# Residual attention scaled by a SiLU gate from a quantized feed-forward network

A Trainium2 kernel in raw Bass, and a series of changes to it. Each change is traced through the code, then its result is given.

The kernel walks the rows in sets of four 128-row groups and then group by group. In the first phase the Vector engine normalises rows, the Tensor engine forms the shared query projection and the `fc1` and `fc2` products in PSUM pairs PA to PD, and the Scalar and Vector engines turn them into hidden values and a gate. In the second phase the Tensor engine computes `scores` from three rotating key and query stacks, the Scalar engine writes exponentials into a three-slot `ring`, and `weigh` accumulates each group into one of two PSUM banks of PD. The Vector engine normalises and adds the projection bias, the Pool engine multiplies by the gate and adds the reloaded rows, and the Sync engine moves stacks, shifts and outputs. Each engine runs its own queue, and semaphore counts order every shared buffer.

## The inputs

The reference program's inputs, by name, type and shape:

~~~text
L0_attn_x: float32 [2, 2048, 256]
L0_attn_wq: float32 [256, 256]
L0_attn_bq: float32 [256]
L0_attn_wu: float32 [256, 256]
L0_attn_bu: float32 [256]
L0_ffn_ln_gamma: float32 [256]
L0_ffn_ln_beta: float32 [256]
L0_ffn_fc1_q: int32 [256, 1024]
L0_ffn_fc1_scales: float32 [2, 1024]
L0_ffn_fc1_bias: float32 [1024]
L0_ffn_fc2_q: int32 [1024, 256]
L0_ffn_fc2_scales: float32 [8, 256]
L0_ffn_fc2_bias: float32 [256]
~~~

## The kernel

This version passes the check below. Parts that the changes do not touch are left out, as marked.

~~~python
import concourse.bass as bass
from concourse import mybir
from contextlib import ExitStack
COMMON_MAX_LIMIT = 60.0
def attention_times_ffn_gate(
    nc: bass.Bass,
    x: bass.AP,
    wqT: bass.AP,
    bq: bass.AP,
    wuT: bass.AP,
    bu: bass.AP,
    ln_gamma: bass.AP,
    ln_beta: bass.AP,
    fc1_q: bass.AP,
    fc1_scales: bass.AP,
    fc1_bias: bass.AP,
    fc2_q: bass.AP,
    fc2_scales: bass.AP,
    fc2_bias: bass.AP,
    out: bass.AP,
    qT_scratch: bass.AP,
    shift_scratch: bass.AP,
):
# ... lines 24 to 26 left out
    ALU = mybir.AluOpType
    ACT = mybir.ActivationFunctionType
    AX = mybir.AxisListType
    P = 128
    ROWS, EMB = x.shape
    HD = 16
    CH = EMB // HD
    GROUPS = ROWS // P
    TOK = P * CH
    GPS = 4
    SETS = GROUPS // GPS
    SR = GPS * P
    EH = EMB // P
    F = fc1_q.shape[1]
    FC = F // P
    FB = EMB
    EPS = 1e-5
    SCALE = float(EMB) ** -0.5
    LN_STEPS = 30
    NB = 3
    QT = 512
    QS = TOK // QT
    VW = 32
    STACK_DMAS = 6
    GEN_DMAS = 5
# ... lines 52 to 59 left out
    with ctx:
        def sb(name, shape, dt=fp32):
            return ctx.enter_context(nc.sbuf_tensor(name, shape, dt))
        def sem(name):
            return ctx.enter_context(nc.semaphore(name))
# ... lines 65 to 69 left out
        with ExitStack() as ffn:
            w1_hi = ffn.enter_context(nc.sbuf_tensor("w1_hi", [P, EH, F], f32r))
            w1_lo = ffn.enter_context(nc.sbuf_tensor("w1_lo", [P, EH, F], f32r))
            hT_hi = ffn.enter_context(nc.sbuf_tensor("hT_hi", [P, EH * SR], f32r))
            hT_lo = ffn.enter_context(nc.sbuf_tensor("hT_lo", [P, EH * SR], f32r))
            y_more = ffn.enter_context(nc.sbuf_tensor("y_more", [P, 4, SR], fp32))
        keys += [sb(f"keys{b}", [P, TOK], f32r) for b in range(1, NB)]
        queries += [sb(f"queries{b}", [P, TOK], f32r) for b in range(1, NB)]
        with ExitStack() as ffn:
            y_part = ffn.enter_context(nc.sbuf_tensor("y_part", [P, SR], fp32))
            y_sum = ffn.enter_context(nc.sbuf_tensor("y_sum", [P, SR], fp32))
        values = [sb(f"values{b}", [P, CH, VW]) for b in range(NB)]
        w2 = sb("w2", [P, FC, EMB])
        wq_sb = sb("wq_sb", [P, EH, EMB])
        wu_sb = sb("wu_sb", [P, EH, EMB])
        bq_b = sb("bq_b", [P, EMB])
        bu_b = sb("bu_b", [P, EMB])
        b2_b = sb("b2_b", [P, EMB])
        b1_c = sb("b1_c", [P, FC])
        s1_c = sb("s1_c", [P, FC, EH])
# ... lines 90 to 124 left out
        attnT = hT[:, 0:EH * P].rearrange("p (h n) -> p h n", h=EH)
        s_sb = [xn[:, 0, :], xn[:, 1, :]]
        res = [xn[:, 2, :], xn[:, 3, :]]
        rden = hn[:, 0, 0:CH].rearrange("p (c q) -> p c q", c=CH // QS)
        neg = hn[:, 2:4, :].rearrange("p a b -> p (a b)")
        neg_hi = qT_hi[:, 0, :, :].rearrange("p a b -> p (a b)")
        neg_lo = qT_lo[:, 0, :, :].rearrange("p a b -> p (a b)")
        PA, PB, PC, PD = [ctx.enter_context(nc.psum_tensor(f"pair{i}", [P, 2 * QT], fp32)) for i in range(4)]
        score_ps = [PA, PB, PC]
        fc1_ps = [PC, PB, PC, PB, PC, PB, PC, PC]
        acc_ps = [PD[:, 0:QT], PD[:, QT:2 * QT]]
        x_loaded = sem("x_loaded")
        small_loaded = sem("small_loaded")
        columns_loaded = sem("columns_loaded")
        w1_loaded = sem("w1_loaded")
        w2_loaded = sem("w2_loaded")
        wu_loaded = sem("wu_loaded")
        w1_ready = sem("w1_ready")
        w2_ready = sem("w2_ready")
# ... lines 144 to 203 left out
        def after(eng, s, count):
            if not isinstance(count, int) or count > 0:
                eng.wait_ge(s, count)
        def all_sets(eng, step):
            step(0, 0, True, False)
            with eng.Fori(0, (SETS - 2) // 2) as i:
                step(i * 2 + 1, 1, False, False)
                step(i * 2 + 2, 0, False, False)
            step(SETS - 1, 1, False, True)
        def all_groups(eng, step):
            step(0, 0, True, False)
            with eng.Fori(0, (GROUPS - 2) // 6) as i:
                for u in range(6):
                    step(i * 6 + (u + 1), (u + 1) % 6, False, False)
            step(GROUPS - 1, (GROUPS - 1) % 6, False, True)
        block = ctx.enter_context(nc.Block())
        @block.sync
        def _(sp):
            def load_x(s):
                after(sp, xn_ready, s)
                sp.dma_start(x_in[:, :, :], x_set[s]).then_inc(x_loaded, 16)
            def save_qT(s):
                sp.wait_ge(qT_hi_ready, s + 1)
                for h in range(EH):
                    sp.dma_start(qT_w[s, h, 0], qT_hi[:, h, :, :].bitcast(fp32)).then_inc(qT_saved, 16)
                sp.wait_ge(qT_lo_ready, s + 1)
                for h in range(EH):
                    sp.dma_start(qT_w[s, h, 1], qT_lo[:, h, :, :].bitcast(fp32)).then_inc(qT_saved, 16)
            def load_stack(g, b, s_done):
                sp.dma_start(keys[b][0:32, :].bitcast(fp32).rearrange("p (h n) -> p h n", h=EH), qT_r[g]).then_inc(s_done, 16)
                sp.dma_start(keys[b][32:64, :].bitcast(fp32).rearrange("p (h n) -> p h n", h=EH), qT_r[g]).then_inc(s_done, 16)
                sp.dma_start(queries[b][0:32, :].bitcast(fp32).rearrange("p (h n) -> p h n", h=EH), qT_r[g]).then_inc(s_done, 16)
                sp.dma_start(queries[b][32:48, :].bitcast(fp32).rearrange("p (h n) -> p h n", h=EH), qT_r[g, 16:32]).then_inc(s_done, 16)
                sp.dma_start(queries[b][48:64, :].bitcast(fp32).rearrange("p (h n) -> p h n", h=EH), qT_r[g, 0:16]).then_inc(s_done, 16)
            def first_phase(s, odd, first, last):
                if not last:
                    load_x(s + 1)
                save_qT(s)
# ... lines 242 to 245 left out
            sp.dma_start(wq_sb[:, :, :], wqT.rearrange("(k p) n -> p k n", p=P)).then_inc(small_loaded, 16)
            sp.dma_start(st2.rearrange("p (k n) -> p k n", k=FC), fc2_q.rearrange("(k p) n -> p k n", p=P)).then_inc(w2_loaded, 16)
            for k in range(FC):
                sp.dma_start(st2s[:, k * EMB:(k + 1) * EMB], fc2_scales[k:k + 1, :].to_broadcast([P, EMB])).then_inc(w2_loaded, 16)
            sp.dma_start(bu_b[:, :], bu[None, :].to_broadcast([P, EMB])).then_inc(wu_loaded, 16)
            sp.dma_start(wu_sb[:, :, :], wuT.rearrange("(k p) n -> p k n", p=P)).then_inc(wu_loaded, 16)
            all_sets(sp, first_phase)
            sp.wait_ge(qT_saved, SETS * 2 * EH * 16)
            sp.wait_ge(consts_ready, 1)
            sp.wait_ge(flag_ready, 1)
            wide = sp.value_load(flag[0:1, 0:1])
            with sp.If(wide):
                load_stack(0, 0, gen_loaded)
                with sp.Fori(1, GROUPS) as g:
                    sp.wait_ge(gen_scored, g * (2 * CH))
                    load_stack(g, 0, gen_loaded)
                sp.wait_ge(gen_scored, GROUPS * 2 * CH)
            load_stack(0, 0, stack_loaded[0])
            sp.wait_ge(late_consts, 2)
            for g in range(1, NB):
                load_stack(g, g, stack_loaded[g])
            sp.wait_ge(neg_ready, 2)
            sp.dma_start(sh_w[0], neg_hi.bitcast(fp32).rearrange("p (b r) -> p b r", b=4)).then_inc(shift_saved, 16)
            sp.dma_start(sh_w[1], neg_lo.bitcast(fp32).rearrange("p (b r) -> p b r", b=4)).then_inc(shift_saved, 16)
            sp.wait_ge(shift_saved, 32)
            for g in range(NB):
                sp.dma_start(queries[g][64:66, :].bitcast(fp32), sh_r[g]).then_inc(stack_loaded[g], 16)
            sp.wait_ge(xn_ready, SETS)
            def attention(g, u, first, last):
                sp.dma_start(x_re[u % 2], x_grp[g]).then_inc(x_reloaded[u % 2], 16)
                if not last:
                    sp.wait_ge(scored, (g + 1) * (2 * CH))
                    load_stack(g + NB, u % NB, stack_loaded[u % NB])
                    sp.dma_start(queries[u % NB][64:66, :].bitcast(fp32), sh_r[g + NB]).then_inc(stack_loaded[u % NB], 16)
                if not first:
                    sp.wait_ge(res_ready, g)
                    sp.dma_start(out_grp[g - 1], res[(u + 1) % 2]).then_inc(stored[(u + 1) % 2], 16)
            def attention_all():
                attention(0, 0, True, False)
                with sp.Fori(0, (GROUPS - 2) // 6 - 1) as i:
                    for u in range(6):
                        attention(i * 6 + (u + 1), (u + 1) % 6, False, False)
                for g in range(GROUPS - 7, GROUPS):
                    attention(g, g % 6, False, g + NB >= GROUPS)
# ... lines 290 to 295 left out
        def _(pool):
            pool.dma_start(b1_c[:, :], fc1_bias).then_inc(columns_loaded, 16)
            pool.dma_start(s1_c[:, :, :], fc1_scales).then_inc(columns_loaded, 16)
            pool.dma_start(gamma_c[:, :], ln_gamma).then_inc(columns_loaded, 16)
            pool.dma_start(beta_c[:, :], ln_beta).then_inc(columns_loaded, 16)
# ... lines 301 to 305 left out
            def seed_gate(s):
                after(pool, xn_ready, s + 1)
                pool.tensor_tensor(gate[:, bass.ds(s * (GPS * EMB), GPS * EMB)].rearrange("p (g e) -> p g e", g=GPS),
                                   xn[:, :, :], b2_b[:, :].unsqueeze(1).to_broadcast([P, GPS, EMB]),
                                   ALU.add).then_inc(gate_seeded, 1)
            def first_phase(s, odd, first, last):
                after(pool, q_tile_ready, s + 1)
                after(pool, norm2_ready, s)
                pool.tensor_tensor(q_sq[:, :], q_tile[:, :, :].rearrange("p g e -> p (g e)"),
                                   q_tile[:, :, :].rearrange("p g e -> p (g e)"), ALU.mult).then_inc(q_sq_ready, 1)
                if first:
                    pool.wait_ge(w1_ready, 1)
                    pool.wait_ge(w2_ready, 1)
                pool.tensor_copy(q_rows[:, bass.ds(s * (GPS * EMB), GPS * EMB)],
                                 q_tile[:, :, :].rearrange("p g e -> p (g e)")).then_inc(q_rows_saved, 1)
                if not last:
                    seed_gate(s + 1)
# ... lines 323 to 328 left out
            pool.wait_ge(w_step, 4)
            pool.wait_ge(w2_loaded, 16 * (1 + FC))
            pool.tensor_tensor(w2[:, :, :].rearrange("p k n -> p (k n)"), w2[:, :, :].rearrange("p k n -> p (k n)"),
                               st2s, ALU.mult).then_inc(w2_ready, 1)
            pool.memset(keys[0][:, :].bitcast(fp32), 0.0)
            pool.memset(queries[0][:, :].bitcast(fp32), 0.0)
            pool.memset(nmax[:, :], 0.0).then_inc(pool_step, 1)
            pool.wait_ge(pool_step, 4)
            pool.memset(keys[0][64:66, :].bitcast(fp32), 1.0).then_inc(consts_ready, 1)
            pool.wait_ge(consts_ready, 1)
            all_sets(pool, first_phase)
            def build_values(g, b):
                after(pool, pv_done, (g - (NB - 1)) * CH)
                pool.tensor_copy(values[b][:, :, 0:HD].rearrange("p (h c) d -> p h c d", h=EH),
                                 q_rows[:, bass.ds(g * EMB, EMB)].rearrange("p (h d c) -> p h c d", h=EH, d=HD))\
                    .then_inc(values_ready, 1)
            def finish(g, b, n):
                pool.wait_ge(s_ready, n)
                after(pool, stored[b], (g - b) * 8)
                pool.tensor_tensor(res[b], s_sb[b], gate[:, bass.ds(g * EMB, EMB)], ALU.mult).then_inc(gated, 1)
                pool.wait_ge(gated, n + 1)
                pool.wait_ge(x_reloaded[b], (g - b) * 8 + 16)
                pool.tensor_tensor(res[b], res[b], x_re[b], ALU.add).then_inc(res_ready, 1)
            pool.wait_ge(y_ready, SETS * FC)
            pool.wait_ge(fc2_in_psum, SETS - 1)
            pool.wait_ge(q_rows_saved, SETS)
            pool.wait_ge(gate_seeded, SETS)
            for b in range(1, NB):
                pool.memset(keys[b][:, :].bitcast(fp32), 0.0)
                last = pool.memset(queries[b][:, :].bitcast(fp32), 0.0)
            for b in range(NB):
                last = pool.memset(values[b][:, :, :], 0.0)
            last.then_inc(late_consts, 1)
            pool.wait_ge(late_consts, 1)
            for b in range(NB):
                last = pool.memset(values[b][:, :, HD:HD + 1], 1.0)
            last.then_inc(pool_step, 1)
            pool.wait_ge(pool_step, 5)
            for b in range(1, NB):
                last = pool.memset(keys[b][64:66, :].bitcast(fp32), 1.0)
            last.then_inc(late_consts, 1)
            pool.wait_ge(late_consts, 2)
            pool.wait_ge(hn_ready, SETS)
            pool.wait_ge(q_rows_saved, SETS)
            build_values(0, 0)
            build_values(1, 1)
            pool.wait_ge(gate_ready, SETS)
            pool.sem_inc(gated, 1)
            def steady(g, u, first, last):
                if not last:
                    if not (isinstance(g, int) and g + 2 >= GROUPS):
                        build_values(g + 2, (u + 2) % NB)
                if not first:
                    finish(g - 1, (u + 1) % 2, g)
# ... lines 383 to 391 left out
        def _(act):
            def turn_xn(s):
                act.wait_ge(xnT_in_psum, s + 1)
                act.activation(xnT[:, :], PA[:, :], ACT.Copy).then_inc(xnT_ready, 1)
            def round_h(s):
                act.wait_ge(hT_ready, s + 1)
                after(act, fc1_in_psum, s * FC)
                act.activation(hT_hi[:, :], hT[:, :], ACT.Copy).then_inc(hT_hi_ready, 1)
            def silu_gate(s):
                act.wait_ge(z_added, s + 1)
                part = gate[:, bass.ds(s * (GPS * EMB), GPS * EMB)]
                act.activation(part, part, ACT.Silu).then_inc(gate_ready, 1)
            def first_phase(s, odd, first, last):
                for f in range(FC):
                    act.wait_ge(fc1_in_psum, s * FC + (f + 1))
                    act.activation(y_part[:, :], fc1_ps[f][:, 0:SR], ACT.Identity, bias=b1_c[:, f:f + 1],
                                   scale=s1_c[:, f, 0:1]).then_inc(y_part_ready, 1)
                    act.wait_ge(y_sum_ready, s * FC + (f + 1))
                    if f == 0 and not first:
                        after(act, fc2_in_psum, s - 1 if isinstance(s, int) else 0)
                    act.activation(yT[odd][f], y_sum[:, :], ACT.Silu).then_inc(y_ready, 1)
                    if f == 0:
                        act.wait_ge(qT_in_psum, s + 1)
                        after(act, qT_saved, s * (2 * EH * 16))
                        act.activation(qT_hi[:, :, :, :].rearrange("p h g r -> p (h g r)"), PB[:, :], ACT.Copy)\
                            .then_inc(qT_hi_ready, 1)
                    if f == 5 and not last:
                        turn_xn(s + 1)
                if not last:
                    round_h(s + 1)
                if not first:
                    silu_gate(s - 1)
            flat_hi, flat_lo = (w[:, :, :].rearrange("p k n -> p (k n)") for w in (w1_hi, w1_lo))
            act.wait_ge(w1_loaded, 16)
            act.activation(st1f, st1, ACT.Copy, bias=-128.0).then_inc(w_step, 1)
            act.wait_ge(w_step, 1)
            act.activation(flat_hi, st1f, ACT.Copy).then_inc(w_step, 1)
            turn_xn(0)
# ... lines 430 to 432 left out
            round_h(0)
            act.wait_ge(w2_loaded, 16 * (1 + FC))
            act.wait_ge(w_step, 3)
            act.activation(w2[:, :, :].rearrange("p k n -> p (k n)"), st2, ACT.Copy, bias=-128.0).then_inc(w_step, 1)
            act.wait_ge(small_loaded, 48)
            act.wait_ge(columns_loaded, 64)
            all_sets(act, first_phase)
            silu_gate(SETS - 1)
            def attention(g, u, first, last):
                for c in range(CH):
                    for h in range(2):
                        half = (u * CH + c) * 2 + h
                        act.wait_ge(scored, g * (2 * CH) + (2 * c + h + 1))
                        if h == 0:
                            after(act, pv_done, g * CH + (c - (NB - 1)))
                        at = ((u * CH + c) % NB) * QS * QT + h * 2 * QT
                        act.activation(ring[:, at:at + 2 * QT], score_ps[half % NB][:, :], ACT.Exp,
                                       scale=SCALE).then_inc(exped, 1)
            act.wait_ge(fc2_in_psum, SETS)
            all_groups(act, attention)
        @block.vector
        def _(dve):
            def layer_norm(s):
                step = [0]
                def link(ins):
                    step[0] += 1
                    ins.then_inc(ln_step, 1)
                    dve.wait_ge(ln_step, s * LN_STEPS + step[0])
# ... lines 461 to 497 left out
            def turn_h(s):
                dve.wait_ge(hT_in_psum, s + 1)
                for h in range(EH):
                    last = dve.tensor_scalar(hT[:, h * SR:(h + 1) * SR], PB[:, h * SR:(h + 1) * SR],
                                             gamma_c[:, h:h + 1], beta_c[:, h:h + 1], ALU.mult, ALU.add)
                last.then_inc(hT_ready, 1)
            def split_h(s):
                dve.wait_ge(hT_hi_ready, s + 1)
                dve.wait_ge(hT_ready, s + 1)
                dve.tensor_tensor(hT_lo[:, :], hT[:, :], hT_hi[:, :].bitcast(fp32), ALU.subtract)\
                    .then_inc(hT_lo_ready, 1)
            def hidden(s, f):
                dve.wait_ge(y_part_ready, s * FC + (f + 1))
                dve.scalar_tensor_tensor(out=y_sum[:, :], in0=fc1_ps[f][:, SR:2 * SR], scalar=s1_c[:, f, 1:2],
                                         in1=y_part[:, :], op0=ALU.mult, op1=ALU.add).then_inc(y_sum_ready, 1)
            def add_z(s):
                dve.wait_ge(fc2_in_psum, s + 1)
                dve.wait_ge(gate_seeded, s + 1)
                part = gate[:, bass.ds(s * (GPS * EMB), GPS * EMB)]
                dve.scalar_tensor_tensor(out=part, in0=PD[:, :], scalar=0.5, in1=part, op0=ALU.mult, op1=ALU.add)\
                    .then_inc(z_added, 1)
            def find_shift(part):
                if part == 0:
                    dve.wait_ge(norm2_ready, SETS)
                    dve.wait_ge(pool_step, 4)
                    dve.tensor_reduce(nmax[:, :], norm2[:, :], AX.X, ALU.max).then_inc(shift_step, 1)
                elif part == 1:
                    dve.wait_ge(shift_pe, 1)
                    dve.tensor_reduce(top[:, :], PA[0:1, 0:P], AX.X, ALU.max).then_inc(shift_step, 1)
                    dve.wait_ge(shift_step, 2)
                    dve.tensor_scalar(flag[:, :], top[:, :], COMMON_MAX_LIMIT / SCALE, None, ALU.is_gt).then_inc(flag_ready, 1)
                elif part == 2:
                    dve.wait_ge(shift_pe, 2)
                    dve.tensor_copy(nmax[:, :], PA[:, QT:QT + 1]).then_inc(shift_step, 1)
                    dve.wait_ge(shift_step, 3)
                    dve.tensor_scalar(shift[:, :], norm2[:, :], nmax[:, 0:1], None, ALU.max).then_inc(shift_step, 1)
                    dve.wait_ge(flag_ready, 1)
                    wide = dve.value_load(flag[0:1, 0:1])
                    with dve.If(wide):
                        dve.wait_ge(norm2_ready, SETS)
                        dve.wait_ge(shift_step, 4)
                        dve.memset(q_sq[:, :], 0.0).then_inc(gen_reduced, 1)
                        dve.wait_ge(gen_reduced, 1)
                        with dve.Fori(0, GROUPS) as g:
                            for c in range(CH):
                                for h in range(2):
                                    dve.wait_ge(gen_scored, g * (2 * CH) + (2 * c + h + 1))
                                    dve.tensor_reduce(q_sq[:, bass.ds(g * (2 * CH) + (2 * c + h), 1)],
                                                      PA[:, :], AX.X, ALU.max).then_inc(gen_reduced, 1)
                        dve.wait_ge(gen_reduced, GROUPS * 2 * CH + 1)
                        dve.tensor_reduce(shift[:, :], q_sq[:, :].rearrange("p (t h) -> p t h", h=2), AX.X, ALU.max)\
                            .then_inc(shift_step, 1)
                        dve.wait_ge(shift_step, 5)
                    dve.wait_ge(shift_step, 4)
                    dve.tensor_copy(nmax[:, :], shift[:, 0:1]).then_inc(shift_ready, 1)
                else:
                    dve.wait_ge(shift_pe, 3)
                    dve.wait_ge(qT_saved, SETS * 2 * EH * 16)
                    dve.tensor_scalar(neg, PA[:, 0:QT], -1.0, None, ALU.mult).then_inc(neg_ready, 1)
                    dve.tensor_scalar(neg_hi, PA[:, 0:QT], -1.0, None, ALU.mult).then_inc(shift_ready, 1)
                    dve.wait_ge(neg_ready, 1)
                    dve.wait_ge(shift_ready, 2)
                    dve.tensor_tensor(neg_lo, neg, neg_hi.bitcast(fp32), ALU.subtract).then_inc(neg_ready, 1)
            def first_phase(s, odd, first, last):
                norm = None if last else layer_norm(s + 1)
                if first:
                    dve.wait_ge(low_in_psum, 1)
                    dve.tensor_reduce(low_top[:, :], PC[0:1, 0:P], AX.X, ALU.max).then_inc(low_top_ready, 1)
                    dve.wait_ge(low_top_ready, 1)
                    dve.tensor_scalar(w_flag[:, :], low_top[:, :], 0.0, None, ALU.is_gt).then_inc(w_flag_ready, 1)
                dve.wait_ge(q_in_psum, s + 1)
                after(dve, q_sq_ready, s)
                after(dve, q_rows_saved, s)
                after(dve, qT_in_psum, s)
                dve.tensor_tensor(q_tile[:, :, :], PA[:, :].rearrange("p (g e) -> p g e", g=GPS),
                                  bq_b[:, :].unsqueeze(1).to_broadcast([P, GPS, EMB]), ALU.add)\
                    .then_inc(q_tile_ready, 1)
                hidden(s, 0)
                dve.wait_ge(qT_hi_ready, s + 1)
                after(dve, qT_saved, s * (2 * EH * 16))
                dve.tensor_tensor(qT_lo[:, :, :, :].rearrange("p h g r -> p (h g r)"), PB[:, :],
                                  qT_hi[:, :, :, :].rearrange("p h g r -> p (h g r)").bitcast(fp32),
                                  ALU.subtract).then_inc(qT_lo_ready, 1)
                for f in range(1, FC):
                    hidden(s, f)
                    if 1 <= f <= 6 and not last:
                        next(norm)
                    if f == (2 if last else 7):
                        dve.wait_ge(q_sq_ready, s + 1)
                        dve.tensor_reduce(norm2[:, bass.ds(s * (GPS * CH), GPS * CH)].rearrange("p (t c) -> p t c", c=CH // EH),
                                          q_sq[:, :].rearrange("p (t d c) -> p t c d", d=HD, c=CH // EH), AX.X, ALU.add)\
                            .then_inc(norm2_ready, 1)
                        if last:
                            find_shift(0)
                    if last and 4 <= f <= 6:
                        find_shift(f - 3)
                if not last:
                    for _ in norm:
                        raise AssertionError("a seventh part")
                    turn_h(s + 1)
                if not first:
                    add_z(s - 1)
                if not last:
                    split_h(s + 1)
            for _ in layer_norm(0):
                pass
            dve.wait_ge(small_loaded, 48)
            dve.wait_ge(columns_loaded, 64)
            dve.tensor_scalar(b2_b[:, :], b2_b[:, :], 0.5, None, ALU.mult).then_inc(b2_halved, 1)
            turn_h(0)
            split_h(0)
            all_sets(dve, first_phase)
            add_z(SETS - 1)
            def normalise(g, b, n):
                dve.wait_ge(pv_done, n * CH)
                dve.tensor_copy(acc_sb, acc_ps[b]).then_inc(acc_copied, 1)
                dve.wait_ge(acc_turned, n)
                turned = acc_ps[b].rearrange("p (c q m) -> p c q m", q=QS, m=VW)
                dve.reciprocal(rden, turned[:, :, :, HD]).then_inc(rden_ready, 1)
                dve.wait_ge(rden_ready, n)
                dve.tensor_tensor(attn[b].rearrange("p (q c d) -> p c q d", q=QS, d=HD), turned[:, :, :, 0:HD],
                                  rden.unsqueeze(3).to_broadcast([P, CH // QS, QS, HD]), ALU.mult)\
                    .then_inc(attn_ready, 1)
            def project(g, b, n):
                dve.wait_ge(attnT_in_psum, n)
                dve.tensor_copy(attnT.rearrange("p h n -> p (h n)"), acc_ps[b][:, 0:EH * P]).then_inc(attnT_ready, 1)
                dve.wait_ge(s_in_psum, n)
                dve.wait_ge(gated, n)
                dve.tensor_tensor(s_sb[b], acc_ps[b][:, 0:EMB], bu_b[:, :], ALU.add).then_inc(s_ready, 1)
            def attention(g, u, first, last):
                if not first:
                    normalise(g - 1, (u + 1) % 2, g)
                    project(g - 1, (u + 1) % 2, g)
            dve.wait_ge(wu_loaded, 32)
            dve.wait_ge(gate_seeded, SETS)
            all_groups(dve, attention)
            normalise(GROUPS - 1, (GROUPS - 1) % 2, GROUPS)
            project(GROUPS - 1, (GROUPS - 1) % 2, GROUPS)
        @block.tensor
        def _(pe):
            def turn_xn(s):
                pe.wait_ge(xn_ready, s + 1)
                after(pe, q_tile_ready, s)
                for h in range(EH):
                    for g in range(GPS):
                        mm = pe.transpose(PA[:, h * SR + g * P:h * SR + (g + 1) * P],
                                          xn[:, g, h * P:(h + 1) * P], ident[:, :])
                mm.then_inc(xnT_in_psum, 1)
            def turn_hn(s):
                pe.wait_ge(hn_ready, s + 1)
                after(pe, y_sum_ready, s * FC - 2)
                for h in range(EH):
                    for g in range(GPS):
                        mm = pe.transpose(PB[:, h * SR + g * P:h * SR + (g + 1) * P],
                                          hn[:, g, h * P:(h + 1) * P], ident[:, :])
                mm.then_inc(hT_in_psum, 1)
            def fc1(s, f, pieces):
                before = max([n for n in range(f) if fc1_ps[n] is fc1_ps[f]], default=-1)
                if before >= 0 or f == 0:
                    after(pe, y_sum_ready, s * FC + before + 1)
                else:
                    pe.wait_ge(qT_lo_ready, s + 1)
                for k in range(EH):
                    for n, (w, h) in enumerate(pieces):
                        mm = pe.matmul(fc1_ps[f][:, k * QT:(k + 1) * QT], w[:, k, f * P:(f + 1) * P],
                                       h[:, k * SR:(k + 1) * SR], start=(n == 0), stop=(n == len(pieces) - 1))
                mm.then_inc(fc1_in_psum, 1)
            def fc2(odd, half):
                g = half // 2
                for k in range(half % 2 * FC // 2, (half % 2 + 1) * FC // 2):
                    mm = pe.matmul(PD[:, g * FB:(g + 1) * FB], yT[odd][k][:, g * P:(g + 1) * P], w2[:, k, :],
                                   start=(k == 0), stop=(k == FC - 1))
                if half == 2 * GPS - 1:
                    mm.then_inc(fc2_in_psum, 1)
            def first_phase(s, odd, first, last):
                pe.wait_ge(xnT_ready, s + 1)
                for g in range(GPS):
                    for k in range(EH):
                        mm = pe.matmul(PA[:, g * FB:(g + 1) * FB], xnT[:, k * SR + g * P:k * SR + (g + 1) * P],
                                       wq_sb[:, k, :], start=(k == 0), stop=(k == EH - 1))
                mm.then_inc(q_in_psum, 1)
                pe.wait_ge(hT_lo_ready, s + 1)
                pe.wait_ge(hT_hi_ready, s + 1)
                if first:
                    pe.wait_ge(w_step, 3)
                    pe.transpose(PC[0:1, 0:P], low_max[:, :], ident[:, :]).then_inc(low_in_psum, 1)
                    pe.wait_ge(w_flag_ready, 1)
                    wide_w.append(pe.value_load(w_flag[0:1, 0:1]))
                with pe.If(wide_w[0]):
                    ffn(s, odd, first, last, [(w1_lo, hT_lo), (w1_lo, hT_hi), (w1_hi, hT_lo), (w1_hi, hT_hi)])
                with pe.Else():
                    ffn(s, odd, first, last, [(w1_hi, hT_lo), (w1_hi, hT_hi)])
# ... lines 690 to 711 left out
            def find_shift(part):
                if part == 0:
                    pe.wait_ge(shift_step, 1)
                    pe.wait_ge(q_tile_ready, SETS)
                    pe.transpose(PA[0:1, 0:P], nmax[:, 0:1], ident[:, :]).then_inc(shift_pe, 1)
                elif part == 1:
                    pe.wait_ge(shift_step, 2)
                    pe.matmul(PA[:, QT:QT + 1], ones_row[0:1, :], top[0:1, 0:1], start=True, stop=True)\
                        .then_inc(shift_pe, 1)
                else:
                    pe.wait_ge(flag_ready, 1)
                    wide = pe.value_load(flag[0:1, 0:1])
                    with pe.If(wide):
                        pe.wait_ge(qT_lo_ready, SETS)
                        pe.wait_ge(shift_step, 4)
                        with pe.Fori(0, GROUPS) as g:
                            pe.wait_ge(gen_loaded, g * (GEN_DMAS * 16) + GEN_DMAS * 16)
                            for c in range(CH):
                                for h in range(2):
                                    pe.wait_ge(gen_reduced, g * (2 * CH) + (2 * c + h + 1))
                                    for j in range(2):
                                        mm = pe.matmul(PA[:, j * QT:(j + 1) * QT], keys[0][:, c * P:(c + 1) * P],
                                                       queries[0][:, (2 * h + j) * QT:(2 * h + j + 1) * QT],
                                                       start=True, stop=True)
                                    mm.then_inc(gen_scored, 1)
                    pe.wait_ge(shift_ready, 1)
                    for b in range(4):
                        mm = pe.transpose(PA[:, b * P:(b + 1) * P], shift[:, b * P:(b + 1) * P], ident[:, :])
                    mm.then_inc(shift_pe, 1)
            wide_w = []
            pe.wait_ge(pool_step, 3)
# ... lines 743 to 746 left out
            all_sets(pe, first_phase)
            pe.wait_ge(y_ready, SETS * FC)
            pe.wait_ge(z_added, SETS - 1)
            for half in range(2 * GPS):
                fc2(1, half)
            def scores(g, u, c):
                if c == 0:
                    pe.wait_ge(stack_loaded[u % NB], stack_count(g, u % NB))
                for h in range(2):
                    half = (u * CH + c) * 2 + h
                    after(pe, exped, g * (2 * CH) + (2 * c + h - (NB - 1)))
                    for j in range(2):
                        q = 2 * h + j
                        mm = pe.matmul(score_ps[half % NB][:, j * QT:(j + 1) * QT], keys[u % NB][:, c * P:(c + 1) * P],
                                       queries[u % NB][:, q * QT:(q + 1) * QT], start=True, stop=True)
                    mm.then_inc(scored, 1)
            def stack_count(g, b):
                return (g - b) * (STACK_DMAS * 16 // NB) + STACK_DMAS * 16
            def weigh(g, u, c):
                if c == 0:
                    pe.wait_ge(values_ready, g + 1)
                pe.wait_ge(exped, g * (2 * CH) + (2 * c + 2))
                at = ((u * CH + c) % NB) * QS * QT
                for q in range(QS):
                    mm = pe.matmul(acc_ps[u % 2][q * VW:(q + 1) * VW, :], values[u % NB][:, c, :],
                                   ring[:, at + q * QT:at + (q + 1) * QT], start=(c == 0), stop=(c == CH - 1),
                                   skip_group_check=True)
                mm.then_inc(pv_done, 1)
            def turn_acc(b, n):
                pe.wait_ge(acc_copied, n)
                for c in range(QT // P):
                    mm = pe.transpose(acc_ps[b][:, c * P:(c + 1) * P], acc_sb[:, c * P:(c + 1) * P], ident[:, :])
                mm.then_inc(acc_turned, 1)
            def turn_attn(b, n):
                pe.wait_ge(attn_ready, n)
                for h in range(EH):
                    mm = pe.transpose(acc_ps[b][:, h * P:(h + 1) * P], attn[b][:, h * P:(h + 1) * P], ident[:, :])
                mm.then_inc(attnT_in_psum, 1)
            def project(b, n):
                pe.wait_ge(attnT_ready, n)
                for h in range(EH):
                    mm = pe.matmul(acc_ps[b][:, 0:EMB], attnT[:, h, :], wu_sb[:, h, :], start=(h == 0), stop=(h == EH - 1))
                mm.then_inc(s_in_psum, 1)
            def attention(g, u, first, last):
                for c in range(CH):
                    if c + 1 < CH:
                        scores(g, u, c + 1)
                    elif not last:
                        scores(g + 1, (u + 1) % 6, 0)
                    weigh(g, u, c)
                    if not first:
                        b = (u + 1) % 2
                        if c == 1:
                            turn_acc(b, g)
                        if c == 3:
                            turn_attn(b, g)
                        if c == 5:
                            project(b, g)
                        if c == CH - 1:
                            pe.wait_ge(s_ready, g)
            pe.wait_ge(shift_pe, 3)
            pe.wait_ge(y_sum_ready, SETS * FC)
            pe.wait_ge(z_added, SETS)
            pe.wait_ge(neg_ready, 2)
            pe.wait_ge(qT_lo_ready, SETS)
            pe.wait_ge(wu_loaded, 32)
            scores(0, 0, 0)
            all_groups(pe, attention)
            turn_acc((GROUPS - 1) % 2, GROUPS)
            turn_attn((GROUPS - 1) % 2, GROUPS)
            project((GROUPS - 1) % 2, GROUPS)
_INS = ["x", "wqT", "bq", "wuT", "bu", "ln_gamma", "ln_beta", "fc1_q", "fc1_scales", "fc1_bias",
        "fc2_q", "fc2_scales", "fc2_bias"]
def kernel(L0_attn_x, L0_attn_wq, L0_attn_bq, L0_attn_wu, L0_attn_bu, L0_ffn_ln_gamma, L0_ffn_ln_beta,
           L0_ffn_fc1_q, L0_ffn_fc1_scales, L0_ffn_fc1_bias, L0_ffn_fc2_q, L0_ffn_fc2_scales, L0_ffn_fc2_bias):
    import numpy as np
    import concourse.bacc as bacc
    from concourse import mybir as mb
    from concourse.bass_utils import run_bass_kernel_spmd as run
    def columns(a):
        return np.asarray(a).reshape(-1, 128).T
    def by_place(a):
        a = np.asarray(a)
        return a.reshape(a.shape[:-1] + (2, 8, 16)).swapaxes(-1, -2).reshape(a.shape)
# ... lines 831 to 837 left out
    for name, a in zip(_INS, arrays):
        a = np.ascontiguousarray(a)
        ins[f"in_{name}"] = a
        args.append(nc.dram_tensor(f"in_{name}", a.shape, mb.dt.from_np(a.dtype), kind="ExternalInput").ap())
    args.append(nc.dram_tensor("out_rows", (rows, shape[2]), mb.dt.float32, kind="ExternalOutput").ap())
    groups = rows // 128
    args.append(nc.dram_tensor("qT_scratch", (groups, 2, 2, 16, 1024), mb.dt.float32, kind="Internal").ap())
    args.append(nc.dram_tensor("shift_scratch", (2, groups * 16, 128), mb.dt.float32, kind="Internal").ap())
# ... lines 846 to 849 left out
~~~

## The check

Each version is built for the chip and then run in the instruction-level simulator with its race detector on. The run must end, and the outputs must be finite and agree with the reference within bounds. A version can fail by a data race (a PSUM bank conflict among them), a semaphore race, a deadlock, NaN or inf, wrong values, a read of memory that it has not written, or a refusal by the build. The simulator fills memory that was never written with NaN and refuses most reads of bytes that still belong to an earlier tile.

## Change 1, to the kernel above

~~~diff
--- before.py
+++ after.py
@@ -443,8 +443,6 @@
                     for h in range(2):
                         half = (u * CH + c) * 2 + h
                         act.wait_ge(scored, g * (2 * CH) + (2 * c + h + 1))
-                        if h == 0:
-                            after(act, pv_done, g * CH + (c - (NB - 1)))
                         at = ((u * CH + c) % NB) * QS * QT + h * 2 * QT
                         act.activation(ring[:, at:at + 2 * QT], score_ps[half % NB][:, :], ACT.Exp,
                                        scale=SCALE).then_inc(exped, 1)
@@ -516,6 +514,11 @@
                 part = gate[:, bass.ds(s * (GPS * EMB), GPS * EMB)]
                 dve.scalar_tensor_tensor(out=part, in0=PD[:, :], scalar=0.5, in1=part, op0=ALU.mult, op1=ALU.add)\
                     .then_inc(z_added, 1)
+            def squared_norms(s):
+                dve.wait_ge(q_sq_ready, s + 1)
+                dve.tensor_reduce(norm2[:, bass.ds(s * (GPS * CH), GPS * CH)].rearrange("p (t c) -> p t c", c=CH // EH),
+                                  q_sq[:, :].rearrange("p (t d c) -> p t c d", d=HD, c=CH // EH), AX.X, ALU.add)\
+                    .then_inc(norm2_ready, 1)
             def find_shift(part):
                 if part == 0:
                     dve.wait_ge(norm2_ready, SETS)
~~~

The change removes the Scalar engine's `pv_done` wait ahead of each `ACT.Exp` write into `ring` and defines a Vector helper, `squared_norms`. Two things are to be checked: whether the remaining `scored` wait orders each `ring` slot's overwrite after the `weigh` matmuls that read that slot, and whether `norm2_ready` still rises exactly once per set with the helper defined beside the existing reduction.

`ring` has NB = 3 slots, chosen by `at = ((u * CH + c) % NB) * QS * QT + h * 2 * QT`. CH is 16, u takes six values, and 96 is a multiple of 3, so with t = g * CH + c the slot is t mod 3. The `ACT.Exp` of step t therefore overwrites what `weigh` of step t - 3 reads.

On the Tensor queue each trip issues `scores` for the next step and then `weigh` for this one, also across a group's end. The order is scores t - 1, weigh t - 2, scores t. The Exp waits for `scored` at 2t + 1, posted by the first half of scores t. The Trainium skill's page "TensorE: Matmul & The Clock Gate" states that matmuls complete in program order, so that count implies that weigh t - 3 has finished reading.

`squared_norms` is defined and the diff adds no call of it. `norm2_ready` is still raised by the reduction under `if f == (2 if last else 7)`, true for one f in each set, so the waits for `s` and `SETS` keep their meaning.

Verdict: it passes the check.

Result: the version passed the check.

## Change 2, to the kernel above

~~~diff
--- before.py
+++ after.py
@@ -609,7 +609,7 @@
             all_sets(dve, first_phase)
             add_z(SETS - 1)
             def normalise(g, b, n):
-                dve.wait_ge(pv_done, n * CH)
+                dve.wait_ge(pv_done, n)
                 dve.tensor_copy(acc_sb, acc_ps[b]).then_inc(acc_copied, 1)
                 dve.wait_ge(acc_turned, n)
                 turned = acc_ps[b].rearrange("p (c q m) -> p c q m", q=QS, m=VW)
~~~

The change makes `normalise` wait for `pv_done` to reach `n` where it waited for `n * CH`. Two things are to be checked: whether that count of `pv_done` implies that all `CH` `weigh` steps of the group have landed in `acc_ps[b]` before the copy to `acc_sb`, and whether no matmul writes the PSUM bank of `acc_ps[b]` during that copy.

`weigh` closes every step with `mm.then_inc(pv_done, 1)`, and a group has CH = 16 steps, so n complete groups stand for 16n increments. The first call of the function is `normalise(0, 0, 1)`. It now waits for 1, which the step c = 0 of group 0 posts. Fifteen more steps still accumulate into `acc_ps[0]`, so the count does not imply a complete group.

`acc_ps[0]` is `PD[:, 0:QT]`, 512 fp32 columns, which is one 2 KiB bank. After step 0 the Tensor engine issues the scores of c = 2 and then `weigh(0, 0, 1)`, whose first matmul writes partitions 0 to 31 of that bank. That step waits only for `exped` at 4. The Tensor engine first waits for `acc_copied` in `turn_acc`, at c == 1 of group 1.

So `dve.tensor_copy(acc_sb, acc_ps[b])` reads all 128 partitions with nothing ordering it against those writes. The Trainium skill's page "PSUM — Partial Sum Buffer" states that two engines on one bank and quadrant collide without arbitration. The copy races.

Verdict: it fails with a data race.

Result: the version failed with a data race.

~~~text
PsumBankConflict: PSUM bank conflict (core 0): DVE READ(pair3) and the earlier PE WRITE(pair3) both use PSUM bank 6, partitions 0-31, and nothing orders them: the earlier instruction is PE instruction #792 and engine DVE is only synchronized with PE instructions through #787. Two engines may not access one 2048-byte PSUM bank within the same 32-partition quadrant at the same time, reads included and whether or not their bytes overlap (here partitions 0-31 on PE and 0-127 on DVE): the bank is one single-ported RAM per partition and the hardware does not arbitrate. On trn2 the NEFF runs to completion and NRT reports TRAINIUM_NC_ERROR_TYPE_PSUM_COLLISION (NRT_EXEC_COMPLETED_WITH_ERR, code 1004), a colliding read can return corrupted data and a colliding Activation or DVE write is mostly dropped; measured for every pairing of a PE write, an Activation read or write and a DVE read or write in one block, clean across quadrants and across banks. Order the two with a semaphore wait, or put them on different banks. (neuron-cc's scheduler fences such pairs, in a pass concourse does not run; Tile serializes the accesses to each PSUM bank.)
[cut]
~~~

## Change 3, on top of change 1

This one passes the check and is taken as given; some later changes start from it.

~~~diff
--- before.py
+++ after.py
@@ -131,7 +131,7 @@
         neg_lo = qT_lo[:, 0, :, :].rearrange("p a b -> p (a b)")
         PA, PB, PC, PD = [ctx.enter_context(nc.psum_tensor(f"pair{i}", [P, 2 * QT], fp32)) for i in range(4)]
         score_ps = [PA, PB, PC]
-        fc1_ps = [PC, PB, PC, PB, PC, PB, PC, PC]
+        fc1_ps = [PC, PC, PB, PC, PB, PC, PB, PC]
         acc_ps = [PD[:, 0:QT], PD[:, QT:2 * QT]]
         x_loaded = sem("x_loaded")
         small_loaded = sem("small_loaded")
@@ -261,14 +261,14 @@
                     load_stack(g, 0, gen_loaded)
                 sp.wait_ge(gen_scored, GROUPS * 2 * CH)
             load_stack(0, 0, stack_loaded[0])
-            sp.wait_ge(late_consts, 2)
-            for g in range(1, NB):
-                load_stack(g, g, stack_loaded[g])
             sp.wait_ge(neg_ready, 2)
             sp.dma_start(sh_w[0], neg_hi.bitcast(fp32).rearrange("p (b r) -> p b r", b=4)).then_inc(shift_saved, 16)
             sp.dma_start(sh_w[1], neg_lo.bitcast(fp32).rearrange("p (b r) -> p b r", b=4)).then_inc(shift_saved, 16)
             sp.wait_ge(shift_saved, 32)
-            for g in range(NB):
+            sp.dma_start(queries[0][64:66, :].bitcast(fp32), sh_r[0]).then_inc(stack_loaded[0], 16)
+            sp.wait_ge(late_consts, 2)
+            for g in range(1, NB):
+                load_stack(g, g, stack_loaded[g])
                 sp.dma_start(queries[g][64:66, :].bitcast(fp32), sh_r[g]).then_inc(stack_loaded[g], 16)
             sp.wait_ge(xn_ready, SETS)
             def attention(g, u, first, last):
@@ -338,7 +338,7 @@
             pool.wait_ge(consts_ready, 1)
             all_sets(pool, first_phase)
             def build_values(g, b):
-                after(pool, pv_done, (g - (NB - 1)) * CH)
+                after(pool, pv_done, g - (NB - 1))
                 pool.tensor_copy(values[b][:, :, 0:HD].rearrange("p (h c) d -> p h c d", h=EH),
                                  q_rows[:, bass.ds(g * EMB, EMB)].rearrange("p (h d c) -> p h c d", h=EH, d=HD))\
                     .then_inc(values_ready, 1)
@@ -406,17 +406,17 @@
                     act.wait_ge(fc1_in_psum, s * FC + (f + 1))
                     act.activation(y_part[:, :], fc1_ps[f][:, 0:SR], ACT.Identity, bias=b1_c[:, f:f + 1],
                                    scale=s1_c[:, f, 0:1]).then_inc(y_part_ready, 1)
-                    act.wait_ge(y_sum_ready, s * FC + (f + 1))
-                    if f == 0 and not first:
-                        after(act, fc2_in_psum, s - 1 if isinstance(s, int) else 0)
-                    act.activation(yT[odd][f], y_sum[:, :], ACT.Silu).then_inc(y_ready, 1)
                     if f == 0:
                         act.wait_ge(qT_in_psum, s + 1)
                         after(act, qT_saved, s * (2 * EH * 16))
                         act.activation(qT_hi[:, :, :, :].rearrange("p h g r -> p (h g r)"), PB[:, :], ACT.Copy)\
                             .then_inc(qT_hi_ready, 1)
-                    if f == 5 and not last:
+                    if f == 6 and not last:
                         turn_xn(s + 1)
+                    act.wait_ge(y_sum_ready, s * FC + (f + 1))
+                    if f == 0 and not first:
+                        after(act, fc2_in_psum, s - 1 if isinstance(s, int) else 0)
+                    act.activation(yT[odd][f], y_sum[:, :], ACT.Silu).then_inc(y_ready, 1)
                 if not last:
                     round_h(s + 1)
                 if not first:
@@ -581,17 +581,16 @@
                 dve.tensor_tensor(qT_lo[:, :, :, :].rearrange("p h g r -> p (h g r)"), PB[:, :],
                                   qT_hi[:, :, :, :].rearrange("p h g r -> p (h g r)").bitcast(fp32),
                                   ALU.subtract).then_inc(qT_lo_ready, 1)
-                for f in range(1, FC):
-                    hidden(s, f)
-                    if 1 <= f <= 6 and not last:
+                for f in range(FC):
+                    if f > 0:
+                        hidden(s, f)
+                    if f <= 5 and not last:
                         next(norm)
-                    if f == (2 if last else 7):
-                        dve.wait_ge(q_sq_ready, s + 1)
-                        dve.tensor_reduce(norm2[:, bass.ds(s * (GPS * CH), GPS * CH)].rearrange("p (t c) -> p t c", c=CH // EH),
-                                          q_sq[:, :].rearrange("p (t d c) -> p t c d", d=HD, c=CH // EH), AX.X, ALU.add)\
-                            .then_inc(norm2_ready, 1)
-                        if last:
-                            find_shift(0)
+                    if f == 6 and not last:
+                        squared_norms(s)
+                    if last and f == 2:
+                        squared_norms(s)
+                        find_shift(0)
                     if last and 4 <= f <= 6:
                         find_shift(f - 3)
                 if not last:
@@ -612,7 +611,7 @@
             all_sets(dve, first_phase)
             add_z(SETS - 1)
             def normalise(g, b, n):
-                dve.wait_ge(pv_done, n * CH)
+                dve.wait_ge(pv_done, n)
                 dve.tensor_copy(acc_sb, acc_ps[b]).then_inc(acc_copied, 1)
                 dve.wait_ge(acc_turned, n)
                 turned = acc_ps[b].rearrange("p (c q m) -> p c q m", q=QS, m=VW)
@@ -648,7 +647,7 @@
                 mm.then_inc(xnT_in_psum, 1)
             def turn_hn(s):
                 pe.wait_ge(hn_ready, s + 1)
-                after(pe, y_sum_ready, s * FC - 2)
+                after(pe, y_sum_ready, s * FC - 1)
                 for h in range(EH):
                     for g in range(GPS):
                         mm = pe.transpose(PB[:, h * SR + g * P:h * SR + (g + 1) * P],
@@ -774,7 +773,8 @@
                     mm = pe.matmul(acc_ps[u % 2][q * VW:(q + 1) * VW, :], values[u % NB][:, c, :],
                                    ring[:, at + q * QT:at + (q + 1) * QT], start=(c == 0), stop=(c == CH - 1),
                                    skip_group_check=True)
-                mm.then_inc(pv_done, 1)
+                if c == CH - 1:
+                    mm.then_inc(pv_done, 1)
             def turn_acc(b, n):
                 pe.wait_ge(acc_copied, n)
                 for c in range(QT // P):
~~~

## Change 4, on top of change 3

~~~diff
--- before.py
+++ after.py
@@ -76,8 +76,7 @@
         keys += [sb(f"keys{b}", [P, TOK], f32r) for b in range(1, NB)]
         queries += [sb(f"queries{b}", [P, TOK], f32r) for b in range(1, NB)]
         with ExitStack() as ffn:
-            y_part = ffn.enter_context(nc.sbuf_tensor("y_part", [P, SR], fp32))
-            y_sum = ffn.enter_context(nc.sbuf_tensor("y_sum", [P, SR], fp32))
+            y_pre = [ffn.enter_context(nc.sbuf_tensor(f"y_pre{i}", [P, SR], fp32)) for i in range(2)]
         values = [sb(f"values{b}", [P, CH, VW]) for b in range(NB)]
         w2 = sb("w2", [P, FC, EMB])
         wq_sb = sb("wq_sb", [P, EH, EMB])
@@ -401,10 +400,14 @@
                 act.wait_ge(z_added, s + 1)
                 part = gate[:, bass.ds(s * (GPS * EMB), GPS * EMB)]
                 act.activation(part, part, ACT.Silu).then_inc(gate_ready, 1)
+            def silu_hidden(s, odd, f):
+                act.wait_ge(y_sum_ready, s * FC + (f + 1))
+                act.activation(yT[odd][f], y_pre[f % 2][:, :], ACT.Silu).then_inc(y_ready, 1)
             def first_phase(s, odd, first, last):
                 for f in range(FC):
                     act.wait_ge(fc1_in_psum, s * FC + (f + 1))
-                    act.activation(y_part[:, :], fc1_ps[f][:, 0:SR], ACT.Identity, bias=b1_c[:, f:f + 1],
+                    after(act, y_ready, s * FC + (f - 1))
+                    act.activation(y_pre[f % 2][:, :], fc1_ps[f][:, 0:SR], ACT.Identity, bias=b1_c[:, f:f + 1],
                                    scale=s1_c[:, f, 0:1]).then_inc(y_part_ready, 1)
                     if f == 0:
                         act.wait_ge(qT_in_psum, s + 1)
@@ -413,10 +416,9 @@
                             .then_inc(qT_hi_ready, 1)
                     if f == 6 and not last:
                         turn_xn(s + 1)
-                    act.wait_ge(y_sum_ready, s * FC + (f + 1))
-                    if f == 0 and not first:
-                        after(act, fc2_in_psum, s - 1 if isinstance(s, int) else 0)
-                    act.activation(yT[odd][f], y_sum[:, :], ACT.Silu).then_inc(y_ready, 1)
+                    if f > 0:
+                        silu_hidden(s, odd, f - 1)
+                silu_hidden(s, odd, FC - 1)
                 if not last:
                     round_h(s + 1)
                 if not first:
@@ -506,8 +508,8 @@
                     .then_inc(hT_lo_ready, 1)
             def hidden(s, f):
                 dve.wait_ge(y_part_ready, s * FC + (f + 1))
-                dve.scalar_tensor_tensor(out=y_sum[:, :], in0=fc1_ps[f][:, SR:2 * SR], scalar=s1_c[:, f, 1:2],
-                                         in1=y_part[:, :], op0=ALU.mult, op1=ALU.add).then_inc(y_sum_ready, 1)
+                dve.scalar_tensor_tensor(out=y_pre[f % 2][:, :], in0=fc1_ps[f][:, SR:2 * SR], scalar=s1_c[:, f, 1:2],
+                                         in1=y_pre[f % 2][:, :], op0=ALU.mult, op1=ALU.add).then_inc(y_sum_ready, 1)
             def add_z(s):
                 dve.wait_ge(fc2_in_psum, s + 1)
                 dve.wait_ge(gate_seeded, s + 1)
@@ -809,11 +811,11 @@
                             pe.wait_ge(s_ready, g)
             pe.wait_ge(shift_pe, 3)
             pe.wait_ge(y_sum_ready, SETS * FC)
-            pe.wait_ge(z_added, SETS)
             pe.wait_ge(neg_ready, 2)
             pe.wait_ge(qT_lo_ready, SETS)
             pe.wait_ge(wu_loaded, 32)
             scores(0, 0, 0)
+            pe.wait_ge(z_added, SETS)
             all_groups(pe, attention)
             turn_acc((GROUPS - 1) % 2, GROUPS)
             turn_attn((GROUPS - 1) % 2, GROUPS)
~~~

The change replaces `y_part` and `y_sum` with two alternating `y_pre` buffers, delays each hidden `Silu` by one step, and moves or drops some waits. Two things are to be checked: whether each `y_pre` buffer is rewritten only after the `Silu` that reads it, and whether `yT[odd][f]` is overwritten only after the `fc2` matmuls that read its earlier contents.

Each Scalar step issues the `Identity` into `y_pre[f % 2]` and then, from f = 1, `silu_hidden(s, odd, f - 1)`; the Silu of step 7 follows the loop. The previous reader of `y_pre[f % 2]` is thus Silu f - 2, or step 6 or 7 of set s - 1 when f is 0 or 1. `y_ready` rises once per Silu, eight per set, so Silu f - 2 brings it to 8s + f - 1, the count in `after(act, y_ready, s * FC + (f - 1))`. That Silu waited for `y_sum_ready`, so the in-place Vector write is covered too.

`yT[odd]` of set s was last used by set s - 2. Silu 0 waits for `y_sum_ready` at 8s + 1, posted by `hidden(s, 0)`. Ahead of it on the in-order Vector queue stands `add_z(s - 2)`, which waits for `fc2_in_psum` at s - 1. `fc2` posts once per set, on its last half, so set s - 2 has been read.

The moved `z_added` wait protects PD; `scores(0, 0, 0)` writes only PA and PB, and every `weigh` follows the wait.

Verdict: it passes the check.

Result: the version passed the check.

## Change 5, on top of change 3

~~~diff
--- before.py
+++ after.py
@@ -647,7 +647,7 @@
                 mm.then_inc(xnT_in_psum, 1)
             def turn_hn(s):
                 pe.wait_ge(hn_ready, s + 1)
-                after(pe, y_sum_ready, s * FC - 1)
+                after(pe, y_sum_ready, s * FC - 2)
                 for h in range(EH):
                     for g in range(GPS):
                         mm = pe.transpose(PB[:, h * SR + g * P:h * SR + (g + 1) * P],
@@ -773,8 +773,7 @@
                     mm = pe.matmul(acc_ps[u % 2][q * VW:(q + 1) * VW, :], values[u % NB][:, c, :],
                                    ring[:, at + q * QT:at + (q + 1) * QT], start=(c == 0), stop=(c == CH - 1),
                                    skip_group_check=True)
-                if c == CH - 1:
-                    mm.then_inc(pv_done, 1)
+                mm.then_inc(pv_done, 1)
             def turn_acc(b, n):
                 pe.wait_ge(acc_copied, n)
                 for c in range(QT // P):
~~~

The change lowers the `y_sum_ready` count in `turn_hn` to `s * FC - 2` and has `weigh` increment `pv_done` at every `c`. Two things are to be checked: whether the `turn_hn` transposes into `PB` follow the last Vector read of `PB` from the previous set, and whether the `pv_done` counts awaited by `normalise` and `build_values` imply complete groups.

In `fc1_ps` of the version it starts from, PB stands at f = 2, 4 and 6. Step 6 is read twice: the Scalar `Identity` reads `fc1_ps[f][:, 0:SR]`, then `hidden` reads `fc1_ps[f][:, SR:2 * SR]` and raises `y_sum_ready` to 7 in set 0. `turn_hn(1)` now waits for 8 - 2 = 6, which `hidden(0, 5)` posts from PC. The removed count of 7 needed `fc1(0, 6)`, so that matmul stands ahead of `turn_hn(1)` on the Tensor queue.

Once `y_sum_ready` is 6, nothing holds the transposes behind the step 6 `Identity`, which waits only for `fc1_in_psum` at 7. The first transposes write columns from 0 of PB, the same 512-column bank that the `Identity` reads on all 128 partitions. Two engines then share a PSUM bank and quadrant without order, and the Vector read in `hidden(0, 6)` is equally unprotected.

`pv_done` at every c gives 16 per group, so `normalise(0, 0, 1)` and `build_values(3, 0)` pass after one step. That second fault belongs to the attention phase, after all first phases, so the conflict on PB is met first.

Verdict: it fails with a data race.

Result: the version failed with a data race.

~~~text
PsumBankConflict: PSUM bank conflict (core 0): PE WRITE(pair1) and the earlier Activation READ(pair1) both use PSUM bank 2, partitions 0-31, and nothing orders them: the earlier instruction is Activation instruction #20 and engine PE is only synchronized with Activation instructions through #18. Two engines may not access one 2048-byte PSUM bank within the same 32-partition quadrant at the same time, reads included and whether or not their bytes overlap (here partitions 0-127 on Activation and 0-127 on PE): the bank is one single-ported RAM per partition and the hardware does not arbitrate. On trn2 the NEFF runs to completion and NRT reports TRAINIUM_NC_ERROR_TYPE_PSUM_COLLISION (NRT_EXEC_COMPLETED_WITH_ERR, code 1004), a colliding read can return corrupted data and a colliding Activation or DVE write is mostly dropped; measured for every pairing of a PE write, an Activation read or write and a DVE read or write in one block, clean across quadrants and across banks. Order the two with a semaphore wait, or put them on different banks. (neuron-cc's scheduler fences such pairs, in a pass concourse does not run; Tile serializes the accesses to each PSUM bank.)
[cut]
~~~

## Change 6, on top of change 3

~~~diff
--- before.py
+++ after.py
@@ -76,8 +76,7 @@
         keys += [sb(f"keys{b}", [P, TOK], f32r) for b in range(1, NB)]
         queries += [sb(f"queries{b}", [P, TOK], f32r) for b in range(1, NB)]
         with ExitStack() as ffn:
-            y_part = ffn.enter_context(nc.sbuf_tensor("y_part", [P, SR], fp32))
-            y_sum = ffn.enter_context(nc.sbuf_tensor("y_sum", [P, SR], fp32))
+            y_pre = [ffn.enter_context(nc.sbuf_tensor(f"y_pre{i}", [P, SR], fp32)) for i in range(2)]
         values = [sb(f"values{b}", [P, CH, VW]) for b in range(NB)]
         w2 = sb("w2", [P, FC, EMB])
         wq_sb = sb("wq_sb", [P, EH, EMB])
@@ -401,10 +400,13 @@
                 act.wait_ge(z_added, s + 1)
                 part = gate[:, bass.ds(s * (GPS * EMB), GPS * EMB)]
                 act.activation(part, part, ACT.Silu).then_inc(gate_ready, 1)
+            def silu_hidden(s, odd, f):
+                act.wait_ge(y_sum_ready, s * FC + (f + 1))
+                act.activation(yT[odd][f], y_pre[f % 2][:, :], ACT.Silu).then_inc(y_ready, 1)
             def first_phase(s, odd, first, last):
                 for f in range(FC):
                     act.wait_ge(fc1_in_psum, s * FC + (f + 1))
-                    act.activation(y_part[:, :], fc1_ps[f][:, 0:SR], ACT.Identity, bias=b1_c[:, f:f + 1],
+                    act.activation(y_pre[f % 2][:, :], fc1_ps[f][:, 0:SR], ACT.Identity, bias=b1_c[:, f:f + 1],
                                    scale=s1_c[:, f, 0:1]).then_inc(y_part_ready, 1)
                     if f == 0:
                         act.wait_ge(qT_in_psum, s + 1)
@@ -413,10 +415,9 @@
                             .then_inc(qT_hi_ready, 1)
                     if f == 6 and not last:
                         turn_xn(s + 1)
-                    act.wait_ge(y_sum_ready, s * FC + (f + 1))
-                    if f == 0 and not first:
-                        after(act, fc2_in_psum, s - 1 if isinstance(s, int) else 0)
-                    act.activation(yT[odd][f], y_sum[:, :], ACT.Silu).then_inc(y_ready, 1)
+                    if f > 0:
+                        silu_hidden(s, odd, f - 1)
+                silu_hidden(s, odd, FC - 1)
                 if not last:
                     round_h(s + 1)
                 if not first:
@@ -506,8 +507,8 @@
                     .then_inc(hT_lo_ready, 1)
             def hidden(s, f):
                 dve.wait_ge(y_part_ready, s * FC + (f + 1))
-                dve.scalar_tensor_tensor(out=y_sum[:, :], in0=fc1_ps[f][:, SR:2 * SR], scalar=s1_c[:, f, 1:2],
-                                         in1=y_part[:, :], op0=ALU.mult, op1=ALU.add).then_inc(y_sum_ready, 1)
+                dve.scalar_tensor_tensor(out=y_pre[f % 2][:, :], in0=fc1_ps[f][:, SR:2 * SR], scalar=s1_c[:, f, 1:2],
+                                         in1=y_pre[f % 2][:, :], op0=ALU.mult, op1=ALU.add).then_inc(y_sum_ready, 1)
             def add_z(s):
                 dve.wait_ge(fc2_in_psum, s + 1)
                 dve.wait_ge(gate_seeded, s + 1)
@@ -809,11 +810,11 @@
                             pe.wait_ge(s_ready, g)
             pe.wait_ge(shift_pe, 3)
             pe.wait_ge(y_sum_ready, SETS * FC)
-            pe.wait_ge(z_added, SETS)
             pe.wait_ge(neg_ready, 2)
             pe.wait_ge(qT_lo_ready, SETS)
             pe.wait_ge(wu_loaded, 32)
             scores(0, 0, 0)
+            pe.wait_ge(z_added, SETS)
             all_groups(pe, attention)
             turn_acc((GROUPS - 1) % 2, GROUPS)
             turn_attn((GROUPS - 1) % 2, GROUPS)
~~~

The change replaces `y_part` and `y_sum` with two alternating `y_pre` buffers, runs each hidden `Silu` one step later, and moves or drops some waits. Two things are to be checked: whether overwriting `yT[odd][f]` is ordered after the `fc2` matmuls that read its earlier contents, and whether the `Identity` write into `y_pre[f % 2]` is ordered after the `Silu` reading that buffer.

`yT[odd]` of set s was last read by the `fc2` matmuls of set s - 2. The Silu of step 0 waits for `y_sum_ready` at 8s + 1, posted by `hidden(s, 0)`. Ahead of that on the in-order Vector queue is `add_z(s - 2)`, which waits for `fc2_in_psum` at s - 1, and `fc2` posts once per set. The overwrite of `yT[odd][f]` is ordered.

In set 0 the Scalar queue holds Identity 0 into `y_pre[0]`, the `qT_hi` copy, Identity 1 into `y_pre[1]`, Silu 0 reading `y_pre[0]`, then Identity 2 writing `y_pre[0]`. Identity 2 waits only for `fc1_in_psum` at 3. `fc1(0, 2)` writes PB and waits for `qT_lo_ready`, which follows the `qT_hi` copy; `fc1(0, 1)` waits for `y_sum_ready` at 1.

Silu 0 posts only `y_ready`, and neither chain contains it. The Trainium skill's page "ScalarE: Activation LUTs" states that back-to-back activations overlap, so a place on the queue is not completion. Identity 2 overwrites `y_pre[0]` unordered with the Silu's read.

Verdict: it fails with a data race.

Result: the version failed with a data race.

~~~text
RaceCondition: Single-core race (core 0)
WRITE(y_pre0) without proper synchronization with prior op READ(y_pre0) which is Activation instruction #10, but this WRITE is only synchronized with Activation instructions through #8.
Prior Instruction I-814 : ACT Activation wait:S[y_sum_ready]>=1 out=[dt.float32@y_more_set:[[2048, 128], [1, 512]]] in=[dt.float32@y_pre0_set:[[512, 128], [1, 512]], 0, 1, 0] func=ActivationFunctionType.Silu  update:S[y_ready]++1
Current Instruction I-816 : ACT Activation wait:S[fc1_in_psum]>=3 out=[dt.float32@y_pre0_set:[[512, 128], [1, 512]]] in=[dt.float32@pair1_set:[[1024, 128], [1, 512]], dt.float32@b1_c_set+2:[[8, 128], [1, 1]], dt.float32@s1_c_set+4:[[16, 128], [1, 1]], 0] func=ActivationFunctionType.Identity  update:S[y_part_ready]++1
~~~

## Change 7, to the kernel above

~~~diff
--- before.py
+++ after.py
@@ -415,8 +415,12 @@
                         after(act, qT_saved, s * (2 * EH * 16))
                         act.activation(qT_hi[:, :, :, :].rearrange("p h g r -> p (h g r)"), PB[:, :], ACT.Copy)\
                             .then_inc(qT_hi_ready, 1)
-                    if f == 5 and not last:
+                    if f == 6 and not last:
                         turn_xn(s + 1)
+                    act.wait_ge(y_sum_ready, s * FC + (f + 1))
+                    if f == 0 and not first:
+                        after(act, fc2_in_psum, s - 1 if isinstance(s, int) else 0)
+                    act.activation(yT[odd][f], y_sum[:, :], ACT.Silu).then_inc(y_ready, 1)
                 if not last:
                     round_h(s + 1)
                 if not first:
~~~

The change moves the Scalar engine's `turn_xn(s + 1)` to `f == 6` and adds a second wait and `Silu` write of `yT[odd][f]` at the end of each step. Two things are to be checked: whether each awaited `y_ready` count implies that the `yT` slices `fc2` reads are written, and whether `xnT_in_psum` can arrive at `f == 6` with every engine still able to proceed.

`y_ready` now rises twice per step, from the existing Silu and from the added one, so 16 times per set. `pe.wait_ge(y_ready, SETS * FC)` asks for eight per set and is met after half the sets, so it no longer implies the last set's `yT` slices. That wait lies behind all first phases.

`turn_xn(s + 1)` needs `xnT_in_psum`, whose transposes wait for `xn_ready` and `q_tile_ready`. The Vector engine takes its six `layer_norm` parts at f = 1 to 6. The sixth follows `hidden(s, 6)`, which needs `y_part_ready` at 8s + 7, posted by the Identity ahead of `turn_xn`. No circle forms among the printed lines.

A third place is met first, in set 0 at f = 0. One Silu writes `yT[0][0]`, the `qT_hi` copy follows, and the added Silu writes `yT[0][0]` again. It waits for `y_sum_ready` at 1, already met before the first Silu. The first posts only `y_ready`, which no wait between them counts. The two writes are unordered. Both read the same `y_sum`, so this overlap alone stores equal bytes on a chip; the early `y_ready` count is the harmful part.

Verdict: it fails with a data race.

Result: the version failed with a data race.

~~~text
RaceCondition: Single-core race (core 0)
WRITE(y_more) without proper synchronization with prior op WRITE(y_more) which is Activation instruction #8, but this WRITE is only synchronized with Activation instructions through #7.
Prior Instruction I-822 : ACT Activation wait:S[y_sum_ready]>=1 out=[dt.float32@y_more_set:[[2048, 128], [1, 512]]] in=[dt.float32@y_sum_set:[[512, 128], [1, 512]], 0, 1, 0] func=ActivationFunctionType.Silu  update:S[y_ready]++1
Current Instruction I-826 : ACT Activation wait:S[y_sum_ready]>=1 out=[dt.float32@y_more_set:[[2048, 128], [1, 512]]] in=[dt.float32@y_sum_set:[[512, 128], [1, 512]], 0, 1, 0] func=ActivationFunctionType.Silu  update:S[y_ready]++1
~~~
